# A change to a kernel

A Trainium2 kernel in raw Bass. Each change is traced through the code before it is run; then its result is given, and at the end why.

## The inputs

The reference program's inputs, by name, type and shape:

~~~text
x: float32 [3125, 256]
src: int32 [50000]
dst: int32 [50000]
edge_weight: float32 [50000]
L0_gnn_W: float32 [4, 256, 64]
L0_gnn_a_src: float32 [4, 64, 1]
L0_gnn_a_dst: float32 [4, 64, 1]
L0_mix_W_qkv: float32 [256, 384]
L0_mix_W_out: float32 [128, 256]
L0_mix_b_out: float32 [256]
L0_ffn_attention_mask: float32 [8, 1, 1, 128]
L0_ffn_wr: float32 [256, 1]
L0_ffn_br: float32 [1]
L0_ffn_w1: float32 [256, 1024]
L0_ffn_b1: float32 [1024]
L0_ffn_w2: float32 [1024, 256]
L0_ffn_b2: float32 [256]
~~~

## The kernel

This version passes the check below. Parts that the changes do not touch are left out, as marked.

~~~python
from contextlib import ExitStack
import numpy as np
import concourse.bass as bass
from concourse import mybir
P = 128
F32 = mybir.dt.float32
BF16 = mybir.dt.bfloat16
I32 = mybir.dt.int32
U16 = mybir.dt.uint16
ALU = mybir.AluOpType
ACT = mybir.ActivationFunctionType
AX = mybir.AxisListType
HEADS, OUT_F = 4, 64
MIX_HEADS, DIM_HEAD = 4, 32
NEG_SLOPE, LN_EPS, DEN_EPS = 0.2, 1e-5, 1e-10
LOWEST = -3.0e38
TILES = 8
HALF = 4
RING = 2
LISTS = 4
BODY = 5
BLOCKS = ((0,), (1,), (2,), (3, 4))
def gps_layer(nc, x_in, src_in, dst_in, ew_in, gw_in, gas_in, gad_in, wqkv_in, wout_in, bout_in,
              wr_in, br_in, w1_in, b1_in, w2_in, b2_in, out):
    N, D = x_in.shape
    E = src_in.shape[0]
    NB = -(-N // P)
    REST = N - (NB - 1) * P
    HF = HEADS * OUT_F
    ROW = HF + HEADS
    QK = MIX_HEADS * DIM_HEAD
    HW = ROW + HEADS
    FF = w1_in.shape[1]
    FC = FF // P
    KC = D // P
    GE = TILES * P
    NG = -(-E // GE)
    EREST = E - (NG - 1) * GE
    PAD = GE - EREST
    PREST = EREST // TILES
    LOOPS = NG // LISTS
    WIDE = 4 * P
    WP = 3 * HEADS
    CHUNKS = -(-N // WIDE)
    TURNS = (LOOPS - 2) // 2
    MADE_AT, MIXED_AT = LISTS - 1, LISTS - 1 + TURNS * LISTS
    KSEL = max(1, int(0.5 * N))
    KK = KSEL - 1 if KSEL > 1 else 1
    assert EREST % TILES == 0 and D == HF == 256 and NB % BODY == 0 and QK == P
    assert TURNS * BODY == NB and sum(map(len, BLOCKS)) == BODY and len(BLOCKS) == LISTS
    htab = nc.dram_tensor("htab", (NB * P, ROW), F32, kind="Internal").ap()
    dstu_d = nc.dram_tensor("dstu_d", (NG, GE), U16, kind="Internal").ap()
    meta_d = nc.dram_tensor("meta_d", (NG, 3), I32, kind="Internal").ap()
    low_d = nc.dram_tensor("low_d", (NG, 1), I32, kind="Internal").ap()
    w_d = nc.dram_tensor("w_d", (NB, P), F32, kind="Internal").ap()
    NORMED = ((0, 1), (1, BODY - 1)) + tuple((lo, BODY) for lo in range(BODY, NB, BODY))
    with ExitStack() as ctx:
        def sb(name, shape, dt=F32):
            return ctx.enter_context(nc.sbuf_tensor(name, shape, dt))
        def sem(name):
            return ctx.enter_context(nc.semaphore(name))
        ps = ctx.enter_context(nc.psum_tensor("ps", [P, 8, 512], F32))
        x = sb("x", [P, NB, D])
        acc = sb("acc", [P, NB, ROW])
# ... lines 65 to 69 left out
        M = sb("M", [P, KC, D])
        wout = sb("wout", [P, D])
        w1 = sb("w1", [P, KC, FF])
        w2 = sb("w2", [P, FC, D])
        b1 = sb("b1", [P, FC])
        b1r = sb("b1r", [FC, P])
        b2b = sb("b2b", [P, D])
# ... lines 77 to 81 left out
        mv = sb("mv", [P, NB, 2])
        rstd = sb("rstd", [P, NB])
# ... lines 84 to 90 left out
        ident = sb("ident", [P, P])
# ... lines 92 to 95 left out
        ones = sb("ones", [1, P])
# ... lines 97 to 113 left out
        G = sb("G", [P, RING, TILES, ROW])
# ... lines 115 to 117 left out
        ob = free[:, (BODY + 2) * D:(BODY + 6) * D].rearrange("p (j n) -> p j n", j=4)
# ... lines 119 to 128 left out
        Fin = sb("Fin", [P, NB])
# ... lines 130 to 135 left out
        rden = sb("rden", [P, 2, NB, HEADS])
# ... lines 137 to 139 left out
        parts = hst[:, 0:2, :]
        iotab = wide[:, :].rearrange("p (b n) -> p b n", b=NB)
        hT = wide[:, 0:2 * FC * P].rearrange("p (s c n) -> p s c n", s=2, c=FC)
        cnt = sb("cnt", [P, NB, 3])
        mw = sb("mw", [P, NB])
        rank = sb("rank", [P, NB])
        wrow = kT[:, :]
        junk = xnT[:, BODY:, :, :].rearrange("p b c n -> p (b c n)")
        wtT = sb("wtT", [NB, P])
        S = {}
        for name in ("constants_ready y_weighted gelu_table masks_ready k_padding_zero wqkv_loaded "
                     "block_iota_ready sp_go table_cast dst_masked gp_go dve_go act_go deviation_ready b_out_loaded "
                     "w_loaded late_weights_loaded a_loaded w_times_a w_a_ready stats_ready mean_var_ready "
                     "rstd_ready xn_ready xn_turned xnT_ready h_projected rows_staged attn_dst_taken "
                     "k_projected k_taken query_turned query_taken b_out_added dst_loaded table_steps tables_stored ranges_loaded "
                     "last_dst_loaded padding_loaded attn_dst_split kmax_steps k_exp ksum_steps pair_made "
                     "pair_taken context_summed context_taken c2_multiplied c2_taken m_multiplied m_taken mix_multiplied mix_added "
                     "edge_max parts_summed logit_sum logit_leaky logit_weighted max_turned running_max exp_ready messages_half messages_ready columns_last columns_block attn_dst_last "
                     "attn_dst_block onehot_half onehot_last onehot_block summed_last summed_block added_last added_block "
                     "added_first sums_split factor_last factor_block factor_first max_kept_first "
                     "max_kept_last max_kept_block final_factors denominator_steps x1_steps weight_ready "
                     "weights_turned weights_taken weights_stored weights_spread counted rank_steps xn2_added "
                     "xn2_ready output_based direct_out xn2_turned xn2T_ready hidden_ready gelu_ready y_ready y_taken out_staged "
                     "split_steps acc_zeroed iota_taken b1_turned b1_taken").split():
            S[name] = sem("s_" + name)
        s_x = [sem(f"ld_x{i}") for i in range(len(NORMED))]
        s_tab = [sem(f"s_tab{i}") for i in range(BODY)]
        s_list = [sem(f"s_list{i}") for i in range(LISTS)]
        s_g = [sem(f"gathered{i}") for i in range(RING)]
        s_out = [sem(f"s_out{i}") for i in range(4)]
        def logits_of(p):
            return ps[:, 0, p * P:p * P + WP * TILES]
        def sums_of(p):
            return ps[:, 3 - 2 * p, 0:ROW]
        exq = ps[:, 7, 256:256 + 4 * TILES].rearrange("p (k h) -> p k h", k=TILES)
        iotap = ps[:, 7, 384:512]
        FIRST_BATCHES = ((0, 1), (1, BODY - 1))
        WT_AT = 7
        DIRECT = NB - 2
        DLP = 10
        TABLES_AT, LISTS_AT = 9, (19,)
        block = ctx.enter_context(nc.Block())
        FIRST, TAIL = range(LISTS), range((LOOPS - 1) * LISTS, NG)
        def looped(eng, lo, hi, step, side=None):
            with eng.Fori(lo, hi):
                for q in range(LISTS):
                    step(None, q, side)
        def unrolled(step, which):
            for g in which:
                step(g, g % LISTS)
        numbers = iter(range(1000))
        def registers(eng, *values):
            made = []
            for v in values:
                made.append(eng.alloc_register(name=f"r{next(numbers)}"))
                eng.reg_mov(made[-1], v)
            return made
        def load_ranges(eng, regs, cursor, slot):
            eng.load([r for k in range(2) for r in regs[slot + k]], meta[0:1, bass.ds(eng.snap(cursor, min_val=0, max_val=(NG - 1) // 2) * 6, 6)])
            eng.reg_add(cursor, cursor, 1)
        def blocks_of(eng, regs, slot):
            return tuple(eng.snap(r, min_val=0, max_val=NB - 1) for r in regs[slot])
        @block.sync
        def _(sp):
            with nc.allow_non_contiguous_dma(reason="weights, edge columns"):
# ... lines 205 to 209 left out
                for which, array in enumerate((gas_in, gad_in)):
                    sp.dma_start(avec[:, which, :], array.rearrange("(a h) o b -> a (h o b)", a=1).to_broadcast([P, HF])).then_inc(S["a_loaded"], 16)
                sp.dma_start(dl[0:NG - 1, :], dst_in[0:full].rearrange("(g j) -> g j", j=GE)).then_inc(S["dst_loaded"], 16)
                sp.dma_start(dl[NG - 1:NG, 0:EREST], dst_in[full:E].rearrange("(g j) -> g j", g=1)).then_inc(S["dst_loaded"], 16)
# ... lines 214 to 225 left out
                def store_tables():
                    sp.wait_ge(S["table_steps"], DLP)
                    sp.wait_ge(S["table_cast"], 1)
                    sp.dma_start(dstu_d[:, :], du[:, :]).then_inc(S["tables_stored"], 16)
                    sp.dma_start(meta_d[:, :], mm[:, :]).then_inc(S["tables_stored"], 16)
                    sp.dma_start(low_d[:, :], dn[:, 6:7]).then_inc(S["tables_stored"], 16)
                def spread_tables():
                    sp.wait_ge(S["tables_stored"], 48)
                    sp.dma_start(meta[:, 0:NG * 3], meta_d.rearrange("(a g) c -> a (g c)", a=1)).then_inc(S["ranges_loaded"], 16)
                    sp.dma_start(low[:, :], low_d.rearrange("(a g) c -> a (g c)", a=1).to_broadcast([P, NG])).then_inc(S["ranges_loaded"], 16)
                    sp.wait_ge(S["constants_ready"], 2)
                    sp.dma_start(dlast[0:PREST, :], dst_in[full:E].rearrange("(p k) -> p k", k=TILES)).then_inc(S["last_dst_loaded"], 16)
                def store_rows(t):
                    sp.wait_ge(S["rows_staged"], t + 1)
                    sp.dma_start(htab[t * P:(t + 1) * P, :], hst[:, t % BODY, :]).then_inc(s_tab[t % BODY], 16)
# ... lines 241 to 278 left out
                sp.wait_ge(S["weights_stored"], 16)
                sp.dma_start(wrow, w_d.rearrange("(a b) p -> a (b p)", a=1).to_broadcast([P, NB * P])).then_inc(S["weights_spread"], 16)
                for t in range(NB):
                    rows = P if t < NB - 1 else REST
                    if t < DIRECT:
                        sp.wait_ge(S["out_staged"], t + 1)
                    else:
                        sp.wait_ge(S["direct_out"], t - DIRECT + 1)
                    sp.dma_start(out[t * P:t * P + rows, :], ob[0:rows, t % 4, :]).then_inc(s_out[t % 4], 16)
                for k in range(4):
                    sp.wait_ge(s_out[k], 16 * len(range(k, NB, 4)))
        @block.gpsimd
        def _(gp):
            gp.memset(x[:, NB - 1, :], 0.0).then_inc(S["constants_ready"], 1)
            gp.memset(dlast[:, :], -1).then_inc(S["constants_ready"], 1)
            gp.memset(dlm[:, :], -1).then_inc(S["constants_ready"], 1)
            gp.iota(iota[:, :], [[1, P]], base=0, channel_multiplier=0, allow_small_or_imprecise_dtypes=True).then_inc(S["constants_ready"], 1)
            gp.iota(part[:, :], [[0, 1]], base=0, channel_multiplier=1, allow_small_or_imprecise_dtypes=True).then_inc(S["constants_ready"], 1)
            gp.iota(nodeid[:, :], [[P, NB]], base=0, channel_multiplier=1, allow_small_or_imprecise_dtypes=True).then_inc(S["constants_ready"], 1)
            gp.iota(blkbase[:, :], [[P, NB]], base=0, channel_multiplier=0, allow_small_or_imprecise_dtypes=True).then_inc(S["constants_ready"], 1)
            gp.memset(eps[:, :], LN_EPS).then_inc(S["constants_ready"], 1)
            gp.memset(ones[:, :], 1.0).then_inc(S["constants_ready"], 1)
            gp.memset(zrow[:, :], 0.0).then_inc(S["constants_ready"], 1)
            gp.memset(meta[:, NG * 3:], 0).then_inc(S["constants_ready"], 1)
# ... lines 303 to 309 left out
            gp.wait_ge(S["constants_ready"], 14)
            gp.tensor_tensor(iotab, iota[:, :].unsqueeze(1).to_broadcast([P, NB, P]), blkbase[:, :].unsqueeze(2).to_broadcast([P, NB, P]), ALU.add).then_inc(S["block_iota_ready"], 1)
            for t in range(NB):
                gp.wait_ge(S["xn_ready"], t + 1)
                gp.memset(acc[:, t, :], 0.0).then_inc(S["acc_zeroed"], 1)
            for j in range(BODY):
                gp.wait_ge(s_tab[j], 16 * (NB // BODY))
            n, lists = registers(gp, 1, 0)
            def step(g, q, side=None):
# ... lines 319 to 324 left out
                for k in range(TILES):
                    if k % HALF == 0 and (g is None or g >= RING):
                        gp.wait_ge(S["messages_ready" if k else "messages_half"], n)
                        gp.sem_inc(S["gp_go"], 1)
                    gp.indirect_dma_start(G[:, q % RING, k, :], None, htab, bass.IndirectOffsetOnAxis(ap=srcr[:, q, k:k + 1], axis=0)).then_inc(s_g[q % RING], 16)
                if g is None or g >= RING:
                    gp.reg_add(n, n, 1)
            unrolled(step, FIRST)
            looped(gp, 1, LOOPS - 1, step)
            unrolled(step, TAIL)
            for t in range(NB):
                gp.wait_ge(S["xn2_ready"], t + 1)
                gp.tensor_tensor(x[:, t, :], x[:, t, :], acc[:, t, 0:D], ALU.add).then_inc(S["xn2_added"], 1)
            for t in range(NB):
                gp.wait_ge(S["xn2_added"], t + 1)
                gp.wait_ge(S["rank_steps"], 2 * t + 2)
                if t >= 4:
                    gp.wait_ge(s_out[t % 4], 16 * (t // 4))
                if t < DIRECT:
                    gp.wait_ge(S["y_taken"], t + 1)
                    gp.tensor_scalar(ob[:, t % 4, :], acc[:, t, 0:D], mw[:, t:t + 1], None, ALU.mult).then_inc(S["y_weighted"], 1)
                    gp.wait_ge(S["y_weighted"], t + 1)
                    gp.tensor_tensor(ob[:, t % 4, :], ob[:, t % 4, :], x[:, t, :], ALU.add).then_inc(S["out_staged"], 1)
                else:
                    gp.tensor_scalar(ob[:, t % 4, :], b2b[:, :], mw[:, t:t + 1], None, ALU.mult).then_inc(S["y_weighted"], 1)
                    gp.wait_ge(S["y_weighted"], t + 1)
                    gp.tensor_tensor(x[:, t, :], ob[:, t % 4, :], x[:, t, :], ALU.add).then_inc(S["output_based"], 1)
        @block.tensor
        def _(pe):
            pe.wait_ge(S["constants_ready"], 15)
            def project(t):
                b = t % 2
                if t == 0:
                    pe.wait_ge(S["w_loaded"], 32)
                    pe.wait_ge(S["w_a_ready"], 1)
                pe.wait_ge(S["xnT_ready"], t + 1)
                if t >= 2:
                    pe.wait_ge(S["attn_dst_taken"], t - 1)
                for kc in range(KC):
                    m = pe.matmul(ps[:, 2 + b, 0:HW], xnT[:, t, kc, :], wbig[:, kc, :], start=(kc == 0), stop=(kc == KC - 1))
                m.then_inc(S["h_projected"], 1)
            def keys(c):
                lo = 4 * c
                if c == 0:
                    pe.wait_ge(S["wqkv_loaded"], 32)
                if c >= 2:
                    pe.wait_ge(S["k_taken"], c - 1)
                wide = min(WIDE, N - c * WIDE)
                for kc in range(KC):
                    nodes = xnT[:, lo:lo + 4, kc, :] if wide == WIDE else xnT[:, lo, kc, 0:wide]
                    m = pe.matmul(ps[:, 5 + c % 2, 0:wide], wqkv[:, kc, QK:2 * QK], nodes, start=(kc == 0), stop=(kc == KC - 1))
                m.then_inc(S["k_projected"], 1)
# ... lines 377 to 393 left out
            def add_dst(p, b, columns):
                for k in range(TILES):
                    m = pe.matmul(ps[:, 0, p * P + WP * k:p * P + WP * (k + 1)], ohT[:, columns, k:GE:TILES], ad3[:, bass.ds(b, 1), :, :].rearrange("p a j h -> p (a j h)"),
                                  start=False, stop=False, skip_group_check=True)
                return m
            def expand(g):
                first, _, last = blocks_of(pe, regs, g % LISTS)
                pe.matmul(logits_of(g % 2), zrow[:, 0:P], zrow[:, 0:WP * TILES], start=True, stop=False, skip_group_check=True)
                with pe.If(first < last):
                    with pe.Fori(first, last) as b:
                        pe.reg_add(expanded, expanded, 1)
                        pe.wait_ge(S["columns_block"], expanded)
                        add_dst(g % 2, b, 1).then_inc(S["attn_dst_block"], 1)
                pe.wait_ge(S["columns_last"], g + 1)
                add_dst(g % 2, last, 0).then_inc(S["attn_dst_last"], 1)
            def turn(g):
                pe.wait_ge(S["edge_max"], g + 1)
                pe.matmul(ps[:, 2, 0:P], rm[:, 0:1].to_broadcast([P, P]), ident[:, :], start=True, stop=True).then_inc(S["max_turned"], 1)
            def add_messages(p, tiles):
                for k in tiles:
                    m = pe.matmul(sums_of(p), oh[:, p, k, :], msg[:, k, :], start=(k == 0), stop=(k == TILES - 1))
                return m
# ... lines 416 to 447 left out
            def add_context(t):
                pe.wait_ge(S["pair_taken"], t + 2)
                return pe.matmul(ps[:, 6, 0:P], pair[:, t % BODY, 0:P], pair[:, t % BODY, P:2 * P], start=False, stop=(t == NB - 1), skip_group_check=True)
# ... lines 451 to 463 left out
            def multiply_context():
                add_context(NB - 2)
                add_context(NB - 1).then_inc(S["context_summed"], 1)
                pe.wait_ge(S["context_taken"], MIX_HEADS)
                pe.wait_ge(S["late_weights_loaded"], 16 * 9)
                pe.matmul(ps[:, 6, 0:D], ctxT[:, :], wout[:, :], start=True, stop=True).then_inc(S["c2_multiplied"], 1)
                pe.wait_ge(S["c2_taken"], 1)
                for kc in range(KC):
                    m = pe.matmul(ps[:, 5, kc * D:(kc + 1) * D], wqT[:, kc, :], C2[:, :], start=True, stop=True)
                m.then_inc(S["m_multiplied"], 1)
                pe.wait_ge(S["m_taken"], 1)
                pe.wait_ge(S["b_out_loaded"], 16)
            def mix(t):
                bank = 4 + t % BODY % 2
                if t:
                    pe.wait_ge(S["mix_added"], t + 1 if t % BODY in (0, 1, 2, 3) else t)
                pe.matmul(ps[:, bank, 0:D], ones[:, :], bout[:, :], start=True, stop=False)
                for kc in range(KC):
                    m = pe.matmul(ps[:, bank, 0:D], xnT[:, t, kc, :], M[:, kc, :], start=False, stop=(kc == KC - 1))
                m.then_inc(S["mix_multiplied"], 1)
# ... lines 484 to 502 left out
            def turn_tokens(t):
                pe.wait_ge(S["xn2_ready"], t + 1)
                if t >= 2:
                    pe.wait_ge(S["xn2T_ready"], t - 1)
                for kc in range(KC):
                    m = pe.transpose(ps[:, t % 2, kc * P:(kc + 1) * P], acc[:, t, kc * P:(kc + 1) * P], ident[:, :])
                m.then_inc(S["xn2_turned"], 1)
            def up(t):
                pe.wait_ge(S["xn2T_ready"], t + 1)
                for half in range(2):
                    if t >= 1:
                        pe.wait_ge(S["gelu_ready"], 2 * t - 1 + half)
                    for c in range(half * FC // 2, (half + 1) * FC // 2):
                        for kc in range(KC):
                            m = pe.matmul(ps[:, 2 + half, (c % 4) * P:(c % 4 + 1) * P], w1[:, kc, c * P:(c + 1) * P], xnT[:, t % BODY, kc, :],
                                          start=(kc == 0), stop=(kc == KC - 1))
                    m.then_inc(S["hidden_ready"], 1)
            def down(t):
                pe.wait_ge(S["gelu_ready"], 2 * t + 1)
                if t == 2:
                    pe.wait_ge(S["b1_taken"], 1)
                if t >= 3:
                    pe.wait_ge(S["y_taken"], t - 2)
                for c in range(FC):
                    if c == FC // 2:
                        pe.wait_ge(S["gelu_ready"], 2 * t + 2)
                    m = pe.matmul(ps[:, 4 + t % 3, 0:D], hT[:, t % 2, c, :], w2[:, c, :], start=(c == 0), stop=(c == FC - 1))
                m.then_inc(S["y_ready"], 1)
            pe.transpose(ps[:, 6, 0:FC], b1r[:, :], ident[0:FC, 0:FC]).then_inc(S["b1_turned"], 1)
            turn_tokens(0)
            for t in range(NB + 1):
                if t < NB:
                    up(t)
                    if t + 1 < NB:
                        turn_tokens(t + 1)
                if t:
                    down(t - 1)
                if t == WT_AT:
                    pe.wait_ge(S["weight_ready"], NB)
                    pe.transpose(ps[0:NB, 7, 0:P], wtok[:, :], ident[:, :]).then_inc(S["weights_turned"], 1)
        @block.scalar
        def _(act):
            act.wait_ge(S["constants_ready"], 8)
            act.activation(negR[:, 0:1], eps[:, 0:1], ACT.Sqrt)
            for i, (base, blocks) in tuple(enumerate(NORMED))[1:3]:
                act.dma_start(x[:, base:base + blocks, :], x_in[base * P:(base + blocks) * P, :].rearrange("(b p) c -> p b c", p=P)).then_inc(s_x[i], 16)
            def deviation(base, n, mvs):
                act.wait_ge(S["mean_var_ready"], mvs)
                act.activation(sd[:, base:base + n], mv[:, base:base + n, 1:2].rearrange("p a b -> p (a b)"), ACT.Sqrt, bias=eps[:, 0:1]).then_inc(S["deviation_ready"], 1)
            def evacuate_h(t):
                act.wait_ge(S["h_projected"], t + 1)
                if t >= BODY:
                    act.wait_ge(s_tab[t % BODY], 16 * (t // BODY))
                act.activation(hst[:, t % BODY, :], ps[:, 2 + t % 2, 0:ROW], ACT.Copy).then_inc(S["rows_staged"], 1)
                act.activation(adst[:, t, :], ps[:, 2 + t % 2, ROW:HW], ACT.Copy).then_inc(S["attn_dst_taken"], 1)
            deviation(0, 1, 1)
            for t in range(NB):
# ... lines 560 to 576 left out
            def exponentiate(i):
                lo, hi = i * BODY * P, min((i + 1) * BODY * P, N)
                act.activation(kT[:, lo:hi], kT[:, lo:hi], ACT.Exp, bias=kmax[:, 1:2], accum_out=ksums[:, i:i + 1]).then_inc(S["k_exp"], 1)
            act.wait_ge(S["kmax_steps"], 2)
            for i in range(NB // BODY):
                exponentiate(i)
            n, n0, cursor, blocks, joined, made = registers(act, 1, 0, 0, 1, 1, 1)
            regs = [registers(act, 0, 0, 0) for _ in range(LISTS)]
            def rescale(f, p, b, done, count, fdone):
                act.sem_inc(S["act_go"], 1)
                act.activation(f[:, p:p + 1], negRlast[:, bass.ds(b, 1)], ACT.Exp, bias=negR[:, p:p + 1], scale=-1.0).then_inc(S[done], 1)
                act.wait_ge(S[done], count)
                act.sem_inc(S["act_go"], 1)
                act.activation(negRlast[:, bass.ds(b, 1)], negR[:, p:p + 1], ACT.Copy).then_inc(S[fdone], 1)
            def split_sums(q):
                first, start, _ = blocks_of(act, regs, q)
                act.wait_ge(S["added_last"], n0)
                act.sem_inc(S["act_go"], 1)
                with act.If(first < start):
                    act.wait_ge(S["summed_last"], n)
                    act.sem_inc(S["act_go"], 1)
                    group = act.snap(n0, min_val=1, max_val=NG) - 1
                    for half in range(2):
                        act.activation(parts[:, half, :], sums_of(q % 2), ACT.Copy, scale=mask[:, half, bass.ds(group, 1)]).then_inc(S["sums_split"], 1)
            def take_pairs(q):
                for s in BLOCKS[q]:
                    act.wait_ge(S["pair_made"], made)
                    act.activation(pair[:, s, :], ps[:, 4 + s % 2, 0:2 * P], ACT.Copy).then_inc(S["pair_taken"], 1)
                    act.reg_add(made, made, 1)
            def step(g, q, side=None):
# ... lines 607 to 615 left out
                if g != 0:
                    split_sums((q - 1) % LISTS)
                act.wait_ge(S["max_kept_last"], n)
                act.wait_ge(S["max_kept_first"], joined)
                act.sem_inc(S["act_go"], 1)
                with act.If(start < last):
                    with act.Fori(start, last) as b:
                        act.wait_ge(S["added_block"], blocks)
                        act.wait_ge(S["max_kept_block"], blocks)
                        act.reg_add(blocks, blocks, 1)
                        rescale(fsc, p, b, "factor_block", blocks, "max_kept_block")
# ... lines 627 to 629 left out
                act.wait_ge(S["added_block"], blocks)
                act.wait_ge(S["max_kept_block"], blocks)
                act.wait_ge(S["max_kept_first"], joined)
                rescale(fsc, p, last, "factor_last", n, "max_kept_last")
# ... lines 634 to 645 left out
            split_sums((NG - 1) % LISTS)
            act.wait_ge(S["max_kept_last"], n)
            act.wait_ge(S["max_kept_block"], blocks)
            act.wait_ge(S["max_kept_first"], joined)
            act.activation(Fin[:, :], negRlast[:, :], ACT.Exp, bias=negR[:, (NG - 1) % 2:(NG - 1) % 2 + 1], scale=-1.0).then_inc(S["final_factors"], 1)
            act.wait_ge(S["b1_turned"], 1)
            act.activation(b1[:, :], ps[:, 6, 0:FC], ACT.Copy).then_inc(S["b1_taken"], 1)
            def take_tokens(t):
                act.wait_ge(S["xn2_turned"], t + 1)
                if t >= BODY:
                    act.wait_ge(S["hidden_ready"], 2 * (t - BODY + 1))
                act.activation(xnT[:, t % BODY, :, :], ps[:, t % 2, 0:D].rearrange("p (c n) -> p c n", c=KC), ACT.Copy).then_inc(S["xn2T_ready"], 1)
            for base, n in FIRST_BATCHES:
                deviation(base, n, NB + base + n)
                if base == 0:
                    take_tokens(0)
            act.activation(negR[:, 0:1], eps[:, 0:1], ACT.Gelu_apprx_tanh).then_inc(S["gelu_table"], 1)
            for t in range(NB):
                if t + 1 < NB:
                    take_tokens(t + 1)
                if t >= 2:
                    act.wait_ge(S["y_ready"], t - 1)
                for half in range(2):
                    act.wait_ge(S["hidden_ready"], 2 * t + 1 + half)
                    for c in range(half * FC // 2, (half + 1) * FC // 2):
                        m = act.activation(hT[:, t % 2, c, :], ps[:, 2 + half, (c % 4) * P:(c % 4 + 1) * P], ACT.Gelu_apprx_tanh, bias=b1[:, c:c + 1])
                    m.then_inc(S["gelu_ready"], 1)
                if t == BODY - 2:
                    deviation(BODY, NB - BODY, 2 * NB)
                if t == WT_AT:
                    act.wait_ge(S["weights_turned"], 1)
                    act.activation(wtT[:, :], ps[0:NB, 7, 0:P], ACT.Copy).then_inc(S["weights_taken"], 1)
        @block.vector
        def _(dve):
            dve.wait_ge(S["constants_ready"], 14)
            dve.tensor_scalar(ident[:, :], iota[:, :], part[:, 0:1], None, ALU.is_equal).then_inc(S["constants_ready"], 1)
            dve.tensor_copy(iotap, iota[:, :]).then_inc(S["iota_taken"], 1)
            dve.tensor_scalar(tri[:, :], iota[:, :], part[:, 0:1], None, ALU.is_lt)
            def statistics(base, n, st0):
                for j in range(n):
                    dve.bn_stats(stats[:, j, :], x[:, base + j, :]).then_inc(S["stats_ready"], 1)
                dve.wait_ge(S["stats_ready"], st0 + n)
                for j in range(n):
                    dve.bn_aggr(mv[:, base + j, :], stats[:, j, :]).then_inc(S["mean_var_ready"], 1)
            def invert(base, n, k):
                dve.wait_ge(S["deviation_ready"], k)
                dve.reciprocal(rstd[:, base:base + n], sd[:, base:base + n]).then_inc(S["rstd_ready"], 1)
                dve.wait_ge(S["rstd_ready"], k)
            def normed(t):
                return dve.tensor_scalar(xn[:, t % BODY, :], x[:, t, :], mv[:, t, 0:1], rstd[:, t:t + 1], ALU.subtract, ALU.mult)
# ... lines 696 to 703 left out
            for s in range(2):
                dve.tensor_tensor(aprod[:, s, :, :], wbig[:, :, 0:HF], avec[:, s:s + 1, :].to_broadcast([P, KC, HF]), ALU.mult).then_inc(S["w_times_a"], 1)
            dve.wait_ge(S["w_times_a"], 2)
            for s in range(2):
# ... lines 708 to 712 left out
            def one_block_statistics(t):
                if t % BODY == 0:
                    dve.wait_ge(s_x[1 + t // BODY], 16 if t < NB - BODY else 32)
                    dve.wait_ge(S["mean_var_ready"], t)
                dve.bn_stats(stats[:, t % BODY, :], x[:, t, :]).then_inc(S["stats_ready"], 1)
                if t % BODY == BODY - 1:
                    dve.wait_ge(S["stats_ready"], t + 1)
                    for j in range(BODY):
                        dve.bn_aggr(mv[:, t + 1 - BODY + j, :], stats[:, j, :]).then_inc(S["mean_var_ready"], 1)
            for t in range(BODY, 2 * BODY):
                one_block_statistics(t)
# ... lines 724 to 802 left out
            def group_max(q, ready):
                dve.wait_ge(S["max_turned"], ready)
                before = -LOWEST if ready == 1 else negR[:, (q + 1) % 2:(q + 1) % 2 + 1]
                dve.tensor_scalar(rj[:, :], ps[:, 2, 0:P], -1.0, before, ALU.mult, ALU.min, accum_out=negR[:, q % 2:q % 2 + 1]).then_inc(S["running_max"], 1)
            def messages(q, half, done):
                tiles = slice(half * HALF, (half + 1) * HALF)
                ex = exq[:, tiles, :].unsqueeze(3).to_broadcast([P, HALF, HEADS, OUT_F])
                dve.tensor_tensor(msg[:, tiles, 0:HF].rearrange("p k (h o) -> p k h o", h=HEADS),
                                  G[:, q % RING, tiles, 0:HF].rearrange("p k (h o) -> p k h o", h=HEADS), ex, ALU.mult).then_inc(S[done], 1)
            def add_block(b, factor, sums, done):
                a = acc[:, bass.ds(b, 1), :].rearrange("p a c -> p (a c)")
                dve.scalar_tensor_tensor(out=a, in0=a, scalar=factor, in1=sums, op0=ALU.mult, op1=ALU.add).then_inc(S[done], 1)
            def mask_dst(q):
                dve.tensor_scalar(dmod[:, q % 2, :], dcr[:, q, :], P - 1, None, ALU.bitwise_and).then_inc(S["dst_masked"], 1)
            def one_hot(g, q, half):
                tiles = slice(half * HALF, (half + 1) * HALF)
                d = dlm[:, tiles] if g == NG - 1 else dmod[:, q % 2, tiles]
                return dve.tensor_tensor(oh[:, q % 2, tiles, :], iotap.unsqueeze(1).to_broadcast([P, HALF, P]),
                                         d.unsqueeze(2).to_broadcast([P, HALF, P]), ALU.is_equal)
            def one_hot_of(g, q, b, half):
                tiles = slice(half * HALF, (half + 1) * HALF)
                d = dlast[:, tiles] if g == NG - 1 else dcr[:, q, tiles]
                return dve.tensor_tensor(oh[:, q % 2, tiles, :], iotab[:, bass.ds(b, 1), :].to_broadcast([P, HALF, P]), d.unsqueeze(2).to_broadcast([P, HALF, P]), ALU.is_equal)
            def one_hots(g, q, masked):
                if g != NG - 1:
                    dve.wait_ge(S["dst_masked"], masked)
                one_hot(g, q, 0).then_inc(S["onehot_half"], 1)
                one_hot(g, q, 1).then_inc(S["onehot_last"], 1)
# ... lines 831 to 883 left out
            def take_context():
                dve.wait_ge(S["k_exp"], NB // BODY)
                dve.tensor_reduce(ksum[:, 0:1], ksums[:, :], AX.X, ALU.add).then_inc(S["ksum_steps"], 1)
                dve.wait_ge(S["ksum_steps"], 1)
                dve.reciprocal(ksum[:, 1:2], ksum[:, 0:1]).then_inc(S["ksum_steps"], 1)
                dve.wait_ge(S["context_summed"], 1)
                for h in range(MIX_HEADS):
                    s = slice(h * DIM_HEAD, (h + 1) * DIM_HEAD)
                    dve.tensor_copy(ctxT[s, s], ps[s, 6, s]).then_inc(S["context_taken"], 1)
                dve.wait_ge(S["c2_multiplied"], 1)
                dve.wait_ge(S["ksum_steps"], 2)
                dve.tensor_scalar(C2[:, :], ps[:, 6, 0:D], ksum[:, 1:2], float(DIM_HEAD) ** -0.5, ALU.mult, ALU.mult).then_inc(S["c2_taken"], 1)
            def add_mix(q):
                for s in BLOCKS[q]:
                    t = dve.snap(u, min_val=0, max_val=NB - 1)
                    a = x[:, bass.ds(t, 1), :].rearrange("p a c -> p (a c)")
                    dve.wait_ge(S["mix_multiplied"], mixed)
                    dve.sem_inc(S["dve_go"], 1)
                    dve.tensor_tensor(a, ps[:, 4 + s % 2, 0:D], a, ALU.add).then_inc(S["mix_added"], 1)
                    dve.reg_add(u, u, 1)
                    dve.reg_add(mixed, mixed, 1)
# ... lines 905 to 928 left out
            unrolled(step, FIRST)
            looped(dve, 1, 1 + TURNS, step)
            take_context()
            looped(dve, 1 + TURNS, LOOPS - 1, step, add_mix)
            unrolled(step, TAIL)
            add_last((NG - 1) % LISTS)
            dve.wait_ge(S["added_last"], n)
            dve.wait_ge(S["added_block"], visited)
            dve.wait_ge(S["final_factors"], 1)
            fb = Fin[:, :].unsqueeze(2).to_broadcast([P, NB, HEADS])
            dve.tensor_tensor(rden[:, 0, :, :], acc[:, 0:NB, HF:ROW], fb, ALU.mult).then_inc(S["denominator_steps"], 1)
            dve.wait_ge(S["denominator_steps"], 1)
            dve.tensor_scalar(rden[:, 1, :, :], rden[:, 0, :, :], DEN_EPS, None, ALU.add).then_inc(S["denominator_steps"], 1)
            dve.wait_ge(S["denominator_steps"], 2)
            dve.reciprocal(rden[:, 0, :, :], rden[:, 1, :, :]).then_inc(S["denominator_steps"], 1)
            dve.wait_ge(S["denominator_steps"], 3)
            dve.tensor_tensor(rden[:, 1, :, :], rden[:, 0, :, :], fb, ALU.mult).then_inc(S["denominator_steps"], 1)
            dve.wait_ge(S["denominator_steps"], 4)
            def add_graph(base, n):
                for j in range(n):
                    t = base + j
                    r = rden[:, 1, t, :].unsqueeze(2).to_broadcast([P, HEADS, OUT_F])
                    dve.tensor_tensor(gsc[:, j, :].rearrange("p (h o) -> p h o", h=HEADS), acc[:, t, 0:HF].rearrange("p (h o) -> p h o", h=HEADS), r, ALU.mult).then_inc(S["x1_steps"], 1)
                dve.wait_ge(S["x1_steps"], 2 * base + n)
                for j in range(n):
                    t = base + j
                    dve.tensor_tensor(x[:, t, :], x[:, t, :], gsc[:, j, :], ALU.add).then_inc(S["x1_steps"], 1)
                dve.wait_ge(S["x1_steps"], 2 * (base + n))
                statistics(base, n, NB + base)
            def norm_tokens(t):
                dve.tensor_scalar(acc[:, t, 0:D], x[:, t, :], mv[:, t, 0:1], rstd[:, t:t + 1], ALU.subtract, ALU.mult).then_inc(S["xn2_ready"], 1)
            def weigh_tokens(t):
                dve.wait_ge(S["xn2_ready"], t + 1)
                if t:
                    dve.wait_ge(S["weight_ready"], t)
                dve.tensor_tensor_reduce(wprod[:, :], acc[:, t, 0:D], wrb[:, :], 1.0, brb[:, 0:1], ALU.mult, ALU.add, wtok[:, t:t + 1]).then_inc(S["weight_ready"], 1)
            def take_output(t):
                dve.wait_ge(S["y_ready"], t + 1)
                dve.wait_ge(S["xn2_added"], t + 1)
                dve.wait_ge(S["weight_ready"], t + 1)
                dve.tensor_tensor(acc[:, t, 0:D], ps[:, 4 + t % 3, 0:D], b2b[:, :], ALU.add).then_inc(S["y_taken"], 1)
            def write_output(t):
                dve.wait_ge(S["y_ready"], t + 1)
                dve.wait_ge(S["output_based"], t - DIRECT + 1)
                dve.scalar_tensor_tensor(out=ob[:, t % 4, :], in0=ps[:, 4 + t % 3, 0:D], scalar=mw[:, t:t + 1], in1=x[:, t, :], op0=ALU.mult, op1=ALU.add).then_inc(S["direct_out"], 1)
            for k, (base, n) in enumerate(FIRST_BATCHES):
                add_graph(base, n)
                invert(base, n, len(NORMED) + 1 + k)
                for t in range(base, base + n):
                    norm_tokens(t)
            for i in range(1, NB // BODY):
                add_graph(i * BODY, BODY)
            invert(BODY, NB - BODY, len(NORMED) + 1 + len(FIRST_BATCHES))
            for t in range(BODY, NB):
                norm_tokens(t)
                weigh_tokens(t - BODY)
                if t % 4 == 3:
                    take_output(t // 4 - 1)
            for t in range(NB - BODY, NB):
                weigh_tokens(t)
            taken = NB // 4 - 1
            def rank_tokens(t):
                wt = wtok[:, t:t + 1]
                lo, hi = t * P, min((t + 1) * P, N)
                if t:
                    dve.wait_ge(S["counted"], 3 * t)
                    dve.tensor_scalar(junk[:, 0:lo], wrow[:, 0:lo], wt, 0.0, ALU.is_ge, ALU.add, accum_out=cnt[:, t, 0:1]).then_inc(S["counted"], 1)
                else:
                    dve.memset(cnt[:, t, 0:1], 0.0).then_inc(S["counted"], 1)
                dve.tensor_scalar(junk[:, lo:N], wrow[:, lo:N], wt, 0.0, ALU.is_gt, ALU.add, accum_out=cnt[:, t, 1:2]).then_inc(S["counted"], 1)
                dve.scalar_tensor_tensor(out=wprod[:, 0:hi - lo], in0=wrow[:, lo:hi], scalar=wt, in1=tri[:, 0:hi - lo], op0=ALU.is_equal, op1=ALU.mult, accum_out=cnt[:, t, 2:3]).then_inc(S["counted"], 1)
                dve.wait_ge(S["counted"], 3 * t + 3)
                dve.tensor_reduce(rank[:, t:t + 1], cnt[:, t, :], AX.X, ALU.add).then_inc(S["rank_steps"], 1)
                dve.wait_ge(S["rank_steps"], 2 * t + 1)
                dve.scalar_tensor_tensor(out=mw[:, t:t + 1], in0=rank[:, t:t + 1], scalar=float(KK), in1=wt, op0=ALU.is_lt, op1=ALU.mult).then_inc(S["rank_steps"], 1)
            ranked = 0
            for t in range(taken, NB):
                if t < DIRECT:
                    take_output(t)
                else:
                    write_output(t)
                if t == WT_AT + 1:
                    dve.wait_ge(S["weights_spread"], 16)
                if t >= WT_AT + 1:
                    for _ in range(min(2, NB - ranked)):
                        rank_tokens(ranked)
                        ranked += 1
            assert ranked == NB
_INS = ["x", "src", "dst", "edge_weight", "L0_gnn_W", "L0_gnn_a_src", "L0_gnn_a_dst", "L0_mix_W_qkv", "L0_mix_W_out",
        "L0_mix_b_out", "L0_ffn_wr", "L0_ffn_br", "L0_ffn_w1", "L0_ffn_b1", "L0_ffn_w2", "L0_ffn_b2"]
def kernel(**inputs):
    import concourse.bacc as _bacc
    from concourse.bass_utils import run_bass_kernel_spmd as _run
    nc = _bacc.Bacc("TRN2", target_bir_lowering=False, num_devices=1)
    arrays, args = {}, []
    for name in _INS:
        a = np.ascontiguousarray(inputs[name])
        arrays[f"in_{name}"] = a
        args.append(nc.dram_tensor(f"in_{name}", a.shape, mybir.dt.from_np(a.dtype), kind="ExternalInput").ap())
    out = nc.dram_tensor("out_0", inputs["x"].shape, F32, kind="ExternalOutput").ap()
# ... lines 1029 to 1032 left out
~~~

## The check

Each version is built for the chip and then run in the instruction-level simulator with its race detector on. The run must end, and the outputs must be finite and agree with the reference within bounds. A version can fail by a data race, a semaphore race, a deadlock, NaN or inf, wrong values, a read of memory that it has not written, or a refusal by the build. The simulator fills memory that was never written with NaN and refuses most reads of bytes that still belong to an earlier tile.

## Change 1, to the kernel above

~~~diff
--- before.py
+++ after.py
@@ -146,6 +146,9 @@
         wrow = kT[:, :]
         junk = xnT[:, BODY:, :, :].rearrange("p b c n -> p (b c n)")
         wtT = sb("wtT", [NB, P])
+        vr = sb("vr", [P, NB])
+        yr = sb("yr", [P, 2, NB])
+        gi = sb("gi", [P, NB], I32)
         S = {}
         for name in ("constants_ready y_weighted gelu_table masks_ready k_padding_zero wqkv_loaded "
                      "block_iota_ready sp_go table_cast dst_masked gp_go dve_go act_go deviation_ready b_out_loaded "
@@ -157,9 +160,9 @@
                      "edge_max parts_summed logit_sum logit_leaky logit_weighted max_turned running_max exp_ready messages_half messages_ready columns_last columns_block attn_dst_last "
                      "attn_dst_block onehot_half onehot_last onehot_block summed_last summed_block added_last added_block "
                      "added_first sums_split factor_last factor_block factor_first max_kept_first "
-                     "max_kept_last max_kept_block final_factors denominator_steps x1_steps weight_ready "
+                     "max_kept_last max_kept_block final_factors denominator_steps newton_steps x1_steps weight_ready "
                      "weights_turned weights_taken weights_stored weights_spread counted rank_steps xn2_added "
-                     "xn2_ready output_based direct_out xn2_turned xn2T_ready hidden_ready gelu_ready y_ready y_taken out_staged "
+                     "xn2_ready direct_out xn2_turned xn2T_ready hidden_ready gelu_ready y_ready y_taken out_staged "
                      "split_steps acc_zeroed iota_taken b1_turned b1_taken").split():
             S[name] = sem("s_" + name)
         s_x = [sem(f"ld_x{i}") for i in range(len(NORMED))]
@@ -173,9 +176,12 @@
             return ps[:, 3 - 2 * p, 0:ROW]
         exq = ps[:, 7, 256:256 + 4 * TILES].rearrange("p (k h) -> p k h", k=TILES)
         iotap = ps[:, 7, 384:512]
-        FIRST_BATCHES = ((0, 1), (1, BODY - 1))
+        ROOTED = ((0, 1), (1, 1))
+        STEPPED = (2, BODY - 2)
+        GUESS, NEWTON = 0x5F3759DF, 3
+        WARM = 24
         WT_AT = 7
-        DIRECT = NB - 2
+        DIRECT = NB - 4
         DLP = 10
         TABLES_AT, LISTS_AT = 9, (19,)
         block = ctx.enter_context(nc.Block())
@@ -333,22 +339,17 @@
             looped(gp, 1, LOOPS - 1, step)
             unrolled(step, TAIL)
             for t in range(NB):
-                gp.wait_ge(S["xn2_ready"], t + 1)
+                gp.wait_ge(S["xn2_ready"], max(t + 1, BODY))
                 gp.tensor_tensor(x[:, t, :], x[:, t, :], acc[:, t, 0:D], ALU.add).then_inc(S["xn2_added"], 1)
-            for t in range(NB):
+            for t in range(DIRECT):
                 gp.wait_ge(S["xn2_added"], t + 1)
                 gp.wait_ge(S["rank_steps"], 2 * t + 2)
                 if t >= 4:
                     gp.wait_ge(s_out[t % 4], 16 * (t // 4))
-                if t < DIRECT:
-                    gp.wait_ge(S["y_taken"], t + 1)
-                    gp.tensor_scalar(ob[:, t % 4, :], acc[:, t, 0:D], mw[:, t:t + 1], None, ALU.mult).then_inc(S["y_weighted"], 1)
-                    gp.wait_ge(S["y_weighted"], t + 1)
-                    gp.tensor_tensor(ob[:, t % 4, :], ob[:, t % 4, :], x[:, t, :], ALU.add).then_inc(S["out_staged"], 1)
-                else:
-                    gp.tensor_scalar(ob[:, t % 4, :], b2b[:, :], mw[:, t:t + 1], None, ALU.mult).then_inc(S["y_weighted"], 1)
-                    gp.wait_ge(S["y_weighted"], t + 1)
-                    gp.tensor_tensor(x[:, t, :], ob[:, t % 4, :], x[:, t, :], ALU.add).then_inc(S["output_based"], 1)
+                gp.wait_ge(S["y_taken"], t + 1)
+                gp.tensor_scalar(ob[:, t % 4, :], acc[:, t, 0:D], mw[:, t:t + 1], None, ALU.mult).then_inc(S["y_weighted"], 1)
+                gp.wait_ge(S["y_weighted"], t + 1)
+                gp.tensor_tensor(ob[:, t % 4, :], ob[:, t % 4, :], x[:, t, :], ALU.add).then_inc(S["out_staged"], 1)
         @block.tensor
         def _(pe):
             pe.wait_ge(S["constants_ready"], 15)
@@ -521,21 +522,29 @@
                 pe.wait_ge(S["gelu_ready"], 2 * t + 1)
                 if t == 2:
                     pe.wait_ge(S["b1_taken"], 1)
-                if t >= 3:
+                if t >= DIRECT + 3:
+                    pe.wait_ge(S["direct_out"], t - DIRECT - 2)
+                elif t >= 3:
                     pe.wait_ge(S["y_taken"], t - 2)
+                if t >= DIRECT:
+                    pe.matmul(ps[:, 4 + t % 3, 0:D], ones[:, :], b2b[0:1, :], start=True, stop=False)
                 for c in range(FC):
                     if c == FC // 2:
                         pe.wait_ge(S["gelu_ready"], 2 * t + 2)
-                    m = pe.matmul(ps[:, 4 + t % 3, 0:D], hT[:, t % 2, c, :], w2[:, c, :], start=(c == 0), stop=(c == FC - 1))
+                    m = pe.matmul(ps[:, 4 + t % 3, 0:D], hT[:, t % 2, c, :], w2[:, c, :], start=(c == 0 and t < DIRECT), stop=(c == FC - 1))
                 m.then_inc(S["y_ready"], 1)
             pe.transpose(ps[:, 6, 0:FC], b1r[:, :], ident[0:FC, 0:FC]).then_inc(S["b1_turned"], 1)
+            for _ in range(WARM):
+                pe.matmul(ps[:, 5, 0:P], ident[:, :], ident[:, :], start=True, stop=True)
             turn_tokens(0)
             for t in range(NB + 1):
                 if t < NB:
                     up(t)
+                    if t == 1:
+                        down(0)
                     if t + 1 < NB:
                         turn_tokens(t + 1)
-                if t:
+                if t >= 2:
                     down(t - 1)
                 if t == WT_AT:
                     pe.wait_ge(S["weight_ready"], NB)
@@ -655,14 +664,12 @@
                 if t >= BODY:
                     act.wait_ge(S["hidden_ready"], 2 * (t - BODY + 1))
                 act.activation(xnT[:, t % BODY, :, :], ps[:, t % 2, 0:D].rearrange("p (c n) -> p c n", c=KC), ACT.Copy).then_inc(S["xn2T_ready"], 1)
-            for base, n in FIRST_BATCHES:
+            for base, n in ROOTED:
                 deviation(base, n, NB + base + n)
                 if base == 0:
                     take_tokens(0)
             act.activation(negR[:, 0:1], eps[:, 0:1], ACT.Gelu_apprx_tanh).then_inc(S["gelu_table"], 1)
             for t in range(NB):
-                if t + 1 < NB:
-                    take_tokens(t + 1)
                 if t >= 2:
                     act.wait_ge(S["y_ready"], t - 1)
                 for half in range(2):
@@ -670,6 +677,8 @@
                     for c in range(half * FC // 2, (half + 1) * FC // 2):
                         m = act.activation(hT[:, t % 2, c, :], ps[:, 2 + half, (c % 4) * P:(c % 4 + 1) * P], ACT.Gelu_apprx_tanh, bias=b1[:, c:c + 1])
                     m.then_inc(S["gelu_ready"], 1)
+                    if half == 0 and t + 1 < NB:
+                        take_tokens(t + 1)
                 if t == BODY - 2:
                     deviation(BODY, NB - BODY, 2 * NB)
                 if t == WT_AT:
@@ -935,15 +944,17 @@
             dve.wait_ge(S["added_last"], n)
             dve.wait_ge(S["added_block"], visited)
             dve.wait_ge(S["final_factors"], 1)
-            fb = Fin[:, :].unsqueeze(2).to_broadcast([P, NB, HEADS])
-            dve.tensor_tensor(rden[:, 0, :, :], acc[:, 0:NB, HF:ROW], fb, ALU.mult).then_inc(S["denominator_steps"], 1)
-            dve.wait_ge(S["denominator_steps"], 1)
-            dve.tensor_scalar(rden[:, 1, :, :], rden[:, 0, :, :], DEN_EPS, None, ALU.add).then_inc(S["denominator_steps"], 1)
-            dve.wait_ge(S["denominator_steps"], 2)
-            dve.reciprocal(rden[:, 0, :, :], rden[:, 1, :, :]).then_inc(S["denominator_steps"], 1)
-            dve.wait_ge(S["denominator_steps"], 3)
-            dve.tensor_tensor(rden[:, 1, :, :], rden[:, 0, :, :], fb, ALU.mult).then_inc(S["denominator_steps"], 1)
-            dve.wait_ge(S["denominator_steps"], 4)
+            def denominators(lo, n, done):
+                part_of = slice(lo, lo + n)
+                f = Fin[:, part_of].unsqueeze(2).to_broadcast([P, n, HEADS])
+                dve.tensor_tensor(rden[:, 0, part_of, :], acc[:, part_of, HF:ROW], f, ALU.mult).then_inc(S["denominator_steps"], 1)
+                dve.wait_ge(S["denominator_steps"], done + 1)
+                dve.tensor_scalar(rden[:, 1, part_of, :], rden[:, 0, part_of, :], DEN_EPS, None, ALU.add).then_inc(S["denominator_steps"], 1)
+                dve.wait_ge(S["denominator_steps"], done + 2)
+                dve.reciprocal(rden[:, 0, part_of, :], rden[:, 1, part_of, :]).then_inc(S["denominator_steps"], 1)
+                dve.wait_ge(S["denominator_steps"], done + 3)
+                dve.tensor_tensor(rden[:, 1, part_of, :], rden[:, 0, part_of, :], f, ALU.mult).then_inc(S["denominator_steps"], 1)
+                dve.wait_ge(S["denominator_steps"], done + 4)
             def add_graph(base, n):
                 for j in range(n):
                     t = base + j
@@ -969,24 +980,52 @@
                 dve.tensor_tensor(acc[:, t, 0:D], ps[:, 4 + t % 3, 0:D], b2b[:, :], ALU.add).then_inc(S["y_taken"], 1)
             def write_output(t):
                 dve.wait_ge(S["y_ready"], t + 1)
-                dve.wait_ge(S["output_based"], t - DIRECT + 1)
+                dve.wait_ge(S["xn2_added"], t + 1)
+                dve.wait_ge(S["rank_steps"], 2 * t + 2)
+                dve.wait_ge(s_out[t % 4], 16 * (t // 4))
                 dve.scalar_tensor_tensor(out=ob[:, t % 4, :], in0=ps[:, 4 + t % 3, 0:D], scalar=mw[:, t:t + 1], in1=x[:, t, :], op0=ALU.mult, op1=ALU.add).then_inc(S["direct_out"], 1)
-            for k, (base, n) in enumerate(FIRST_BATCHES):
+            def invert_by_steps(base, n, done):
+                s = slice(base, base + n)
+                dve.wait_ge(S["mean_var_ready"], NB + base + n)
+                dve.tensor_scalar(vr[:, s], mv[:, s, 1:2].rearrange("p a b -> p (a b)"), LN_EPS, None, ALU.add).then_inc(S["newton_steps"], 1)
+                dve.wait_ge(S["newton_steps"], done + 1)
+                dve.tensor_scalar(gi[:, s], vr[:, s].bitcast(I32), 1, None, ALU.arith_shift_right).then_inc(S["newton_steps"], 1)
+                dve.wait_ge(S["newton_steps"], done + 2)
+                dve.tensor_scalar(yr[:, 0, s].bitcast(I32), gi[:, s], -1.0, float(GUESS), ALU.mult, ALU.add).then_inc(S["newton_steps"], 1)
+                dve.wait_ge(S["newton_steps"], done + 3)
+                for k in range(NEWTON):
+                    last = k == NEWTON - 1
+                    dve.scalar_tensor_tensor(out=yr[:, 1, s], in0=yr[:, 0, s], scalar=-0.5, in1=yr[:, 0, s], op0=ALU.mult, op1=ALU.mult).then_inc(S["newton_steps"], 1)
+                    dve.wait_ge(S["newton_steps"], done + 4 + 3 * k)
+                    dve.tensor_tensor(yr[:, 1, s], yr[:, 1, s], vr[:, s], ALU.mult).then_inc(S["newton_steps"], 1)
+                    dve.wait_ge(S["newton_steps"], done + 5 + 3 * k)
+                    dve.scalar_tensor_tensor(out=rstd[:, s] if last else yr[:, 0, s], in0=yr[:, 1, s], scalar=1.5, in1=yr[:, 0, s], op0=ALU.add, op1=ALU.mult).then_inc(S["newton_steps"], 1)
+                    dve.wait_ge(S["newton_steps"], done + 6 + 3 * k)
+            denominators(0, BODY, 0)
+            for k, (base, n) in enumerate(ROOTED):
                 add_graph(base, n)
                 invert(base, n, len(NORMED) + 1 + k)
-                for t in range(base, base + n):
-                    norm_tokens(t)
+                norm_tokens(base)
+            add_graph(*STEPPED)
+            invert_by_steps(*STEPPED, 0)
+            for t in range(2, BODY):
+                norm_tokens(t)
+            denominators(BODY, NB - BODY, 4)
+            taken = 0
             for i in range(1, NB // BODY):
                 add_graph(i * BODY, BODY)
-            invert(BODY, NB - BODY, len(NORMED) + 1 + len(FIRST_BATCHES))
+                if i >= 3:
+                    take_output(taken)
+                    taken += 1
+            invert(BODY, NB - BODY, len(NORMED) + 1 + len(ROOTED))
             for t in range(BODY, NB):
                 norm_tokens(t)
                 weigh_tokens(t - BODY)
-                if t % 4 == 3:
-                    take_output(t // 4 - 1)
+                if t % 5 == 4:
+                    take_output(taken)
+                    taken += 1
             for t in range(NB - BODY, NB):
                 weigh_tokens(t)
-            taken = NB // 4 - 1
             def rank_tokens(t):
                 wt = wtok[:, t:t + 1]
                 lo, hi = t * P, min((t + 1) * P, N)
@@ -1003,16 +1042,16 @@
                 dve.scalar_tensor_tensor(out=mw[:, t:t + 1], in0=rank[:, t:t + 1], scalar=float(KK), in1=wt, op0=ALU.is_lt, op1=ALU.mult).then_inc(S["rank_steps"], 1)
             ranked = 0
             for t in range(taken, NB):
+                if t >= WT_AT + 1:
+                    if t == WT_AT + 1:
+                        dve.wait_ge(S["weights_spread"], 16)
+                    for _ in range(min(2, NB - ranked)):
+                        rank_tokens(ranked)
+                        ranked += 1
                 if t < DIRECT:
                     take_output(t)
                 else:
                     write_output(t)
-                if t == WT_AT + 1:
-                    dve.wait_ge(S["weights_spread"], 16)
-                if t >= WT_AT + 1:
-                    for _ in range(min(2, NB - ranked)):
-                        rank_tokens(ranked)
-                        ranked += 1
             assert ranked == NB
 _INS = ["x", "src", "dst", "edge_weight", "L0_gnn_W", "L0_gnn_a_src", "L0_gnn_a_dst", "L0_mix_W_qkv", "L0_mix_W_out",
         "L0_mix_b_out", "L0_ffn_wr", "L0_ffn_br", "L0_ffn_w1", "L0_ffn_b1", "L0_ffn_w2", "L0_ffn_b2"]
~~~

### Trace

**1. The diff, hunk by hunk.**
- Allocations: adds `vr` [P, NB], `yr` [P, 2, NB] and `gi` [P, NB] int32.
- Semaphores: adds `newton_steps`, removes `output_based`.
- Constants: `FIRST_BATCHES` becomes `ROOTED` plus `STEPPED`; `DIRECT` goes from NB - 2 to NB - 4; adds `WARM = 24`.
- Pool engine: `xn2_added` waits for at least BODY `xn2_ready`; the output loop covers only `t < DIRECT`.
- Tensor engine: `down` adds the bias by a one-row matmul for `t >= DIRECT`; warm-up matmuls go to bank 5; `down(0)` moves ahead of `turn_tokens(2)`.
- Scalar engine: `take_tokens(t + 1)` moves between the Gelu halves.
- Vector engine: `denominators` is split; `write_output` has new waits; adds `invert_by_steps`; `take_output` calls are rescheduled; ranks precede outputs in the last loop.

**2. The value of NB.** The constants require `NB % BODY == 0` with BODY 5. The passing code ends with `assert ranked == NB`, and ranks at most two tokens in each trip with t >= 8. That gives 2 * (NB - 8) >= NB, so NB >= 16, hence NB >= 20. With NB = 20, `DIRECT` is 16 and `NB // BODY` is 4. A larger NB only adds trips.

**3. New operands.** The three tensors add 80 + 160 + 80 = 320 bytes per partition at NB = 20; the total cannot be formed. `vr` is written by the first `newton_steps` instruction, `gi` by the second, `yr[:, 0]` by the third and `yr[:, 1]` at the top of each refinement. Each is followed by a wait before its reader. Counts: done + 1, 2, 3, then 4, 5, 6, then 7, 8, 9, then 10, 11, 12, matching twelve increments. The guess `GUESS - (bits >> 1)` goes through the fp32 ALU, since integers are exact only below 2^24 by the Trainium skill's page on VectorE. The rounding loses low bits of a seed, and three Newton steps absorb that. The last product is (1.5 - 0.5·v·y²)·y, the right formula. Raw shifting of int32 is a bit-vector operation, and the operands are SBUF tensors of the same shape.

**4. PSUM on the tensor engine.** Can the warm-up matmuls overwrite bank 5 before its mix result is read? At NB = 20 the last bank-5 mix is t = 18, and `mix(19)` waits `mix_added` 19 because 19 % 5 is 4. `mix_added` 19 includes t = 18, so the read has ended. The operands of these matmuls are `ident`, written long before. Bank 5 is next used by `down(1)`, whose c = 0 has `start=True`, on the same engine.

The bias matmul for t = 16 to 19 has `start=True`, and c = 0 then has `start=False`; the eight products add to the bias on the same columns. `ones` is [1, P] and `b2b[0:1, :]` is [1, D], so K = 1 on both sides. For t = 19 the wait is `direct_out` 1, the read of t = 16 from bank 5. For t = 18 it is `y_taken` 16. Both refer to the bank's previous user.

**5. Scalar engine and tensor engine order.** Trip 0: ACT waits `hidden_ready` 1, does half 0, then waits `xn2_turned` 2. PE reaches `turn_tokens(1)` after `up(0)`, which has no Gelu wait. Trip 1: `up(1)` waits `gelu_ready` 1 and 2, and `down(0)` waits the same two; ACT supplies both in its trip 0. ACT trip 1 then needs `xn2_turned` 3, issued after `down(0)`. ACT trip 2 waits `y_ready` 1, from that `down(0)`. No cycle lies between these two queues.

**6. Deviation counts.** `ROOTED` makes two deviations, as the two former batches did. The big one at ACT t = 3 is therefore number `len(NORMED) + 3`, which is what `invert(BODY, ...)` waits for. Before it, ACT needs `take_tokens(4)`, hence `xn2_ready` 5. DVE reaches that after `invert_by_steps`, without output waits. This too closes.

**7. The moved `take_output`.** The new loop is:
`for i in range(1, NB // BODY): add_graph(i * BODY, BODY); if i >= 3: take_output(taken)`.
At NB = 20 the trips are i = 1, 2, 3, so the third calls `take_output(0)`. What does it wait for? The body, whose upper lines the diff leaves alone, has
`dve.wait_ge(S["y_ready"], t + 1)`, `dve.wait_ge(S["xn2_added"], t + 1)` and `dve.wait_ge(S["weight_ready"], t + 1)`.

- `y_ready` 1 comes from `down(0)`, reachable by step 5.
- `xn2_added` 1 comes from Pool after `xn2_ready` 5, reached by the norms of tokens 0 to 4.
- `weight_ready` 1 comes from `weigh_tokens(0)`: `...wtok[:, t:t + 1]).then_inc(S["weight_ready"], 1)`.

Where is `weigh_tokens(0)` called? Only in `for t in range(BODY, NB): norm_tokens(t); weigh_tokens(t - BODY)`, whose first trip t = 5 stands after the `i` loop and after `invert(BODY, ...)`. It is on the same vector queue, behind the wait that needs it.

**8. Is any other increment able to release it?** In the printed lines `weight_ready` is incremented by `weigh_tokens` alone. `weigh_tokens(t)` for t >= 1 waits for exactly t, and PE waits for NB, both counting one per token from zero. The definition stands in the tail, which is printed whole for this engine. The left-out parts precede it; an increment there would break those counts.

In the old order the first call was at t = 7, after `weigh_tokens(0)`, `(1)` and `(2)`, so the wait was met. In the new order the value is 0 when 1 is awaited, on every schedule, because one engine's instructions issue in program order.

**9. What follows the stall.** DVE stops at i = 3. `norm_tokens(5)` never runs, so PE halts at `turn_tokens(5)` waiting `xn2_ready` 6. ACT halts in `take_tokens(5)`, Pool at `xn2_ready` 6, SP at `weights_stored`. Nothing else supplies the missing increment.

**10. Remaining places, briefly.** `write_output(16)` waits `rank_steps` 34 and `s_out[0]` at 64. Ranks 16 and 17 are made in the same trip ahead of it, and stores 0, 4, 8, 12 give 64. `taken` would be 1 after the `i` loop and 4 after t = 9, 14, 19, consistent with the last loop. `denominators(BODY, NB - BODY, 4)` continues its count at 5 to 8. None of these is reached wrongly before step 7.

**11. Weighing.** The self-wait of step 7 is certain and independent of timing, and no earlier race or illegal operand was found. The forecast is a hang: the vector engine waits for `weight_ready` 1, which only its own later instruction can give.

Verdict before the run: it deadlocks (chance of passing: 3 in 100).

### Result

The version deadlocked.

~~~text
DeadlockException: Deadlock detected!
simulate(): machine quiescent with 30 timeline(s) still parked — deadlock:
  core 0 I-12684: parked on SemWait { wait: SyncWait { sync_type: semaphore, id: 187, ant_name: Some("s_weight_ready"), wait_mode: sem_ge_imm, wait_value: Some(1), wait_reg: None }, receive_overhead_ns: 7 }
  core 0 I-274: parked on SemWait { wait: SyncWait { sync_type: semaphore, id: 189, ant_name: Some("s_weights_taken"), wait_mode: sem_ge_imm, wait_value: Some(1), wait_reg: None }, receive_overhead_ns: 0 }
  core 0 I-6667: parked on SemWait { wait: SyncWait { sync_type: semaphore, id: 195, ant_name: Some("s_xn2_ready"), wait_mode: sem_ge_imm, wait_value: Some(6), wait_reg: None }, receive_overhead_ns: 12 }
[cut]
~~~

## Trying a fix

Step 7 found it: I-12684, parked on s_weight_ready for 1, is the wait in take_output(0). I-6667 (xn2_ready 6) and, likely through left-out lines, I-274 (weights_taken 1) follow from it; the list is cut. weigh_tokens(0) must come first, keeping the early output.

~~~diff
--- before.py
+++ after.py
@@ -1016,10 +1016,13 @@
                 add_graph(i * BODY, BODY)
                 if i >= 3:
+                    weigh_tokens(taken)
                     take_output(taken)
                     taken += 1
+            weighed = taken
             invert(BODY, NB - BODY, len(NORMED) + 1 + len(ROOTED))
             for t in range(BODY, NB):
                 norm_tokens(t)
-                weigh_tokens(t - BODY)
+                if t - BODY >= weighed:
+                    weigh_tokens(t - BODY)
                 if t % 5 == 4:
                     take_output(taken)
~~~

Token 0 is weighed before take_output(0) waits for it, and the later loop skips it, so weight_ready still counts every token once, in order, up to NB. The wait that protects acc stays. The risks are an earlier use of wprod, whose allocation is left out, and of wrb and brb, whose loads are likely covered by c2_multiplied, and a race that the stall hid in the reordered outputs. A pass is likely. Chance of passing: 84 in 100.

The patched version passed the check.

The pass confirms that weighing token 0 before its output ends the stall. By the printed code every token is still counted once. The patched version was not run on a chip. The fault is cured: the wait that guards `acc` stays, and the early output is kept. Only the weighing of the tokens output in the `i` loop moves earlier. Which wait covers `wrb` and `brb` remains a guess at left-out lines.

## Why change 1 failed

A wait can be met only by an increment that does not stand behind it on the same queue. That rests on the code's order and on the Trainium skill's PSUM page, by which VectorE's queue is strict FIFO. Before the change, the weighing calls ahead of the output protected these lines. A chip would hang likewise (not run); the skill's hang page lists unsatisfiable semaphore waits as a cause.

The trace in hindsight. The forecast was right. Step 7 decided it, with step 8 ruling out another increment in the printed code.

Step 9, "SP at `weights_stored`", rests on left-out lines: the message shows a wait on `s_weights_taken`, likely that of the SP store that comes first.

Step 4, "`mix_added` 19 includes t = 18", also rests on left-out lines. `mix(1)` waits for 2 while at most `mix(0)` precedes it, so the passing code needs an unseen increment or call; with one extra increment, 19 would reach only t = 17. The result does not settle that, and the pass shows only that the check found no fault there.

Step 2 shows that NB is at least 20, not that it is 20; the printed shape of `x`, [3125, 256], gives 25. "A larger NB only adds trips" is false. At 25, `mean_var_ready` has reached only NB + 20 when the vector engine stalls at i = 3, so ACT would stop at `deviation(BODY, NB - BODY, 2 * NB)` in its trip t = 3, not in `take_tokens(5)` as step 9 says. Step 7 is unchanged, since i = 3 is still the first trip that calls `take_output`.

To carry over. When a call is moved earlier on one engine, list every semaphore its body waits for, and check that the awaited count can be reached without any increment that stands behind the wait on that engine's queue, or that depends, through another engine, on an instruction behind it.
